# A change to a kernel

A Trainium2 kernel in raw Bass. Each change is traced through the code before it is run; then its result is given, and at the end why.

## The inputs

From the reference program:

~~~python
kernel_name = 'mk_adaln_d2_jaxref_r8_86e89a'
~~~

The reference program's inputs, by name, type and shape:

~~~text
L0_attn_x: float32 [4, 512, 256]
L0_attn_lora_start_indices: int32 [4]
L0_attn_Wq: float32 [256, 256]
L0_attn_Aq: float32 [4, 16, 256]
L0_attn_Bq: float32 [4, 256, 16]
L0_attn_Wk: float32 [256, 256]
L0_attn_Ak: float32 [4, 16, 256]
L0_attn_Bk: float32 [4, 256, 16]
L0_attn_Wv: float32 [256, 256]
L0_attn_Av: float32 [4, 16, 256]
L0_attn_Bv: float32 [4, 256, 16]
L0_attn_Wo: float32 [256, 256]
L0_attn_Ao: float32 [4, 16, 256]
L0_attn_Bo: float32 [4, 256, 16]
L0_ffn_gate_w: float32 [16, 256]
L0_ffn_w_gate: float32 [16, 176, 256]
L0_ffn_w_up: float32 [16, 176, 256]
L0_ffn_w_down: float32 [16, 256, 176]
L0_c: float32 [4, 256]
L0_wmod: float32 [256, 1536]
L1_attn_mask: int32 [2, 1, 256]
L1_attn_in_proj_w: float32 [8512, 256]
L1_attn_conv_w: float32 [4352, 1, 4]
L1_attn_conv_b: float32 [4352]
L1_attn_A_log: float32 [64]
L1_attn_dt_bias: float32 [64]
L1_attn_D: float32 [64]
L1_attn_norm_w: float32 [4096]
L1_attn_out_proj_w: float32 [256, 4096]
L1_ffn_gate_w: float32 [256, 32]
L1_ffn_wg: float32 [32, 256, 96]
L1_ffn_wu: float32 [32, 256, 96]
L1_ffn_wd: float32 [32, 96, 256]
L1_ffn_sg: float32 [256, 192]
L1_ffn_su: float32 [256, 192]
L1_ffn_sd: float32 [192, 256]
L1_c: float32 [4, 256]
L1_wmod: float32 [256, 1536]
~~~

## The kernel

This version passes the check below. Parts that the changes do not touch are left out, as marked.

~~~python
from contextlib import ExitStack
import numpy as np
import concourse.bass as bass
from concourse import mybir
FP32 = mybir.dt.float32
F32R = mybir.dt.float32r
BF16 = mybir.dt.bfloat16
I32 = mybir.dt.int32
U32 = mybir.dt.uint32
ALU = mybir.AluOpType
ACT = mybir.ActivationFunctionType
AX = mybir.AxisListType
P = 128
D = 256
KD = D // P
GROUPS = 4
SEQ = 512
TT = SEQ // P
HEADS, DK = 16, 16
SLOT = 64
RANK, LORAS = 16, 4
EPS = 1e-5
NEG = -3.0e38
SSM_HEADS, SSM_P, SSM_N = 64, 64, 128
INNER = SSM_HEADS * SSM_P
FT = INNER // P
TAPS = 4
E0, TOP0, I0 = 16, 2, 176
E1, TOP1, I1, SHARED = 32, 6, 96, 192
NT = GROUPS * TT
TOKENS = GROUPS * SEQ
ROW = D + 2
Q0 = (TOKENS * TOP0 + E0 * (P - 1)) // P
Q1 = (TOKENS * TOP1 + E1 * (P - 1)) // P
SPREAD = 3
class Tally:
    def __init__(self, sem, base=0):
        self.sem, self.n, self.turn, self.each = sem, base, None, 0
    def add(self, ins):
        self.n += 1
        ins.then_inc(self.sem, 1)
    def now(self):
        return self.n if self.turn is None else self.turn * self.each + self.n
    def enter(self, turn, each):
        self.turn, self.each, self.first = turn, each, self.n
    def leave(self, turns):
        assert self.n - self.first == self.each, (self.n - self.first, self.each)
        self.turn, self.n = None, self.first + turns * self.each
def build(nc, io, order=("attn", "moe0", "ssm", "moe1")):
    ctx = ExitStack()
    with ctx:
        program(nc, io, ctx, order)
def program(nc, io, ctx, order):
    def sb(name, shape, dt=FP32, where=ctx):
        return where.enter_context(nc.sbuf_tensor(name, shape, dt))
    sems = {}
    def sem(name):
        if name not in sems:
            sems[name] = ctx.enter_context(nc.semaphore(name))
        return sems[name]
    bank = [ctx.enter_context(nc.psum_tensor(f"bank{i}", [P, 512], FP32)) for i in range(8)]
# ... lines 62 to 67 left out
    zero_r = sb("zero_r", [P, 512], BF16)
    ones_c = sb("ones_c", [P, 1])
    iota_e = sb("iota_e", [P, E1])
    stats = sb("stats", [P, GROUPS * TT, 6])
    mv = sb("mv", [P, GROUPS * TT, 2])
    rs = sb("rs", [P, 4, GROUPS * TT])
    xn = sb("xn", [P, TT, D])
    h32 = sb("h32", [P, KD, SEQ])
# ... lines 76 to 86 left out
    xs = [nc.dram_tensor(f"sorted_rows{l}", (q * P, ROW), FP32).ap() for l, q in enumerate((Q0, Q1))]
    wi_split = nc.dram_tensor("in_weights_split", (FT, P, 2, 2 * D), FP32).ap()
    wo_kept = nc.dram_tensor("out_weights_normed", (FT, P, D), FP32).ap()
    sums_kept = nc.dram_tensor("running_sums", (GROUPS * FT, 2 * SEQ), FP32).ap()
    sums = [[nc.dram_tensor(f"expert_sums{l}_{a}", (TOKENS + P, D), FP32).ap() for a in range(SPREAD)]
# ... lines 92 to 99 left out
        def __init__(self, e, name, chain):
            self.e, self.name, self.meet = e, name, Tally(met)
            self.own = Tally(chain) if chain is not None else None
            self.calls = {stage: Tally(None) for stage in ("norm",)}
            self.passes, self.waited = sem("waits_passed_" + name), False
        def together(self):
            if self.waited:
                self.passed()
            self.e.drain().then_inc(met, 1)
            self.meet.n += 4
            self.e.wait_ge(met, self.meet.now())
            self.passed()
        def passed(self):
            self.e.sem_inc(self.passes, 1)
            self.waited = False
        def step(self, ins):
            self.own.add(ins)
            self.e.wait_ge(self.own.sem, self.own.now())
            self.waited = True
        def call(self, stage):
            self.calls[stage].n += 1
            return self.calls[stage].now()
        def enter(self, turn, meets, steps, calls):
            self.meet.enter(turn, 4 * meets)
            for stage, tally in self.calls.items():
                tally.enter(turn, calls[stage])
            if self.own is not None:
                self.own.enter(turn, steps)
        def leave(self, turns):
            self.meet.leave(turns)
            for tally in self.calls.values():
                tally.leave(turns)
            if self.own is not None:
                self.own.leave(turns)
# ... lines 134 to 136 left out
    def norm_dve(v, b, layer, meanwhile=None, last=None):
# ... lines 138 to 145 left out
        v.e.wait_ge(s_dve, v.own.now())
        v.e.tensor_scalar(rs[:, 0, 0:TT], mv[:, 0:TT, 1], EPS, None, ALU.add).then_inc(n_var, 1)
        v.e.wait_ge(n_root, c)
        rsqrt_dve(v, TT)
        for i in range(TT):
            v.e.tensor_scalar(xn[:, i, :], x[:, bass.ds(b * TT + i, 1), :], mv[:, i, 0:1],
                              rs[:, 2, i:i + 1], ALU.subtract, ALU.mult).then_inc(n_rows, 1)
        if meanwhile:
            meanwhile()
# ... lines 155 to 167 left out
    def modulation(b, layer, half, k):
        return (mod_t[:, layer, 3 * half + 1, k, bass.ds(b, 1)], mod_t[:, layer, 3 * half + 0, k, bass.ds(b, 1)])
    def rsqrt_dve(v, n):
        v.step(v.e.reciprocal(rs[:, 2, 0:n], rs[:, 1, 0:n]))
        v.step(v.e.tensor_tensor(rs[:, 3, 0:n], rs[:, 0, 0:n], rs[:, 2, 0:n], ALU.mult))
        v.step(v.e.tensor_tensor(rs[:, 3, 0:n], rs[:, 3, 0:n], rs[:, 2, 0:n], ALU.mult))
        v.step(v.e.tensor_scalar(rs[:, 3, 0:n], rs[:, 3, 0:n], -0.5, 1.5, ALU.mult, ALU.add))
        v.step(v.e.tensor_tensor(rs[:, 2, 0:n], rs[:, 2, 0:n], rs[:, 3, 0:n], ALU.mult))
    def norm_act(a, b, layer, last=None):
        c = a.call("norm")
        hb_hi = mixer_rows[layer][0]
        a.e.wait_ge(n_var, c)
        a.e.activation(rs[:, 1, 0:TT], rs[:, 0, 0:TT], ACT.Sqrt).then_inc(n_root, 1)
        a.e.wait_ge(n_turned, c)
        for k in range(KD):
# ... lines 183 to 190 left out
    def norm_pe(t):
        c = t.call("norm")
        for i in range(TT):
            t.e.wait_ge(n_rows, c * TT + (i + 1 - TT))
            for k in range(KD):
                mm = t.e.transpose(bank[k][:, i * P:(i + 1) * P], xn[:, i, k * P:(k + 1) * P], ident[:, :])
        mm.then_inc(n_turned, 1)
        t.together()
    def norm_pool(g):
        g.call("norm")
        g.together()
    NORM_MEETS, NORM_STEPS = 1, TT * 2 + 5 + KD
    def token_major(banks, i):
        return banks[i // 2][:, (i % 2) * D:(i % 2 + 1) * D]
# ... lines 205 to 218 left out
    TAIL_MEETS, TAIL_STEPS = 1, 2 * TT
    ONE_GROUP = {"norm": 1}
# ... lines 221 to 244 left out
    FEATURES = [0, 1, 3, 4]
    FEATURE_BANK = [bank[0], bank[7]]
    GATE_BANKS = [(bank[1], bank[2]), (bank[3], bank[4]), (bank[5], bank[6]), (bank[1], bank[2])]
    MOD_UNITS = [("features", 0), ("gate", 0), ("gate", 1), ("features", 1), ("gate", 2), ("gate", 3)]
    def setup_sync(e):
        small = [(ct[:, :, :, :], io["ct"]), (gwf[:, :, :], io["gw"]), (ident[:, :], io["ident"]),
                 (ident_b[:, :], io["ident_b"]), (iota_e[:, :], io["iota_e"]), (tri_b[:, :], io["tri_b"]),
                 (iota_q[:, :], io["iota_q"]), (steps[:, :], io["steps"]), (tok[:, :], io["tok"]),
                 (blank[:, :], io["blank"])]
        assert SETUP_IN == 16 * len(small)
        for dst, src in small:
            e.dma_start(dst, src).then_inc(s_in, 16)
        for layer in range(2):
            e.dma_start(wmod[:, layer, :, :], io[f"wmod{layer}"]).then_inc(s_wmod[layer], 16)
        e.dma_start(x[:, :, :], io["x"].rearrange("b (i p) d -> p (b i) d", p=P)).then_inc(s_x_in, 16)
    SETUP_IN = 16 * 10
    SETUP_MEETS = 1
    def setup_dve(v):
        e = v.e
        v.own.add(e.memset(zero_b[:, :], 0.0))
        v.own.add(e.memset(zero_r[:, :], 0.0))
        v.own.add(e.memset(ones_c[:, :], 1.0))
        v.own.add(e.memset(ones_e[:, :], 1.0))
        v.own.add(e.memset(ones_b[:, :], 1.0))
# ... lines 269 to 274 left out
        for k in range(KD):
            e.tensor_copy(csb[:, k, :, :, :],
                          cs[:, k, :, :].unsqueeze(3).broadcast_to([P, 2, GROUPS, P])).then_inc(c_read, 1)
        for unit, (what, n) in enumerate(MOD_UNITS):
            if what == "features":
# ... lines 280 to 310 left out
    def setup_pool(g):
        g.together()
# ... lines 313 to 337 left out
    QKV = 3 * D
# ... lines 339 to 368 left out
    PER_GROUP, WKEPT = FT // GROUPS, 3
    s_atn = sem("attention_in")
    s_blank = [sem(f"scratch_blank{l}") for l in range(2)]
    BLANK = 16 * (1 + SPREAD)
    ATN_IN = 16 * 8
# ... lines 374 to 376 left out
    PROJ = (0, 6)
# ... lines 378 to 380 left out
    QOFF = [0, 128, 384, 768]
    UNITS = [[(3, 0)], [(0, 0), (2, 128)], [(1, 0)]]
    TUNITS = [[(0, 0)], [(1, 0), (3, 384)], [(2, 0)]]
    KOFF = {0: 0, 1: 512, 3: 896, 2: 1024}
    TOFF = [(0, 512), (512, 512), (1024, 256)]
    def attn_sync(e, over):
        loads = [(wt[:, :, :], io["wt"]), (la[:, :, :], io["la"]), (lb[:, :, :], io["lb"]),
                 (starts_i[:, :], io["starts"].rearrange("(o n) -> o n", o=1).broadcast_to([LORAS * RANK, LORAS])),
                 (own_id[:, :], io["own_id"]), (bnum[:, :, :], io["bnum"]), (trig[:, :, :, :], io["trig"]),
                 (mask_a[:, :], io["mask_a"])]
# ... lines 391 to 395 left out
        def blank_rows(layer, q):
            e.dma_start(xs[layer].rearrange("(q p) c -> p q c", p=P),
                        blank[:, :].unsqueeze(1).broadcast_to([P, q, ROW])).then_inc(s_blank[layer], 16)
        def blank_sums(layer):
            for a in range(SPREAD):
                e.dma_start(sums[layer][a].rearrange("(r p) d -> p r d", p=P),
                            blank[:, 0:D].unsqueeze(1).broadcast_to([P, NT + 1, D])).then_inc(s_blank[layer], 16)
        def load(f):
            u = f % 2
            if f >= 2:
                e.wait_ge(s_wlo, f - 1)
            e.dma_start(w_raw[:, u, 0:2 * D], io["wi"][f, :, :]).then_inc(s_wraw[u], 16)
            e.dma_start(w_raw[:, u, 2 * D:3 * D], io["wo"][f, :, :]).then_inc(s_wraw[u], 16)
# ... lines 409 to 424 left out
    def attn_dve(v):
# ... lines 426 to 429 left out
        v.step(e.tensor_tensor(cnt[:, :, :], bnum[:, :, :],
                               starts[:, :].unsqueeze(1).broadcast_to([LORAS * RANK, GROUPS, LORAS]), ALU.is_ge))
        v.step(e.tensor_reduce(pick[:, :], cnt[:, :, :], AX.X, ALU.add))
        v.step(e.tensor_scalar(pick[:, :], pick[:, :], -1.0, 0.0, ALU.add, ALU.max))
# ... lines 434 to 436 left out
        with e.Fori(0, GROUPS) as b:
# ... lines 438 to 440 left out
            def effective():
                e.wait_ge(w_ba, b + 1)
                for k in range(KD):
                    for n in range(2):
                        last = e.tensor_tensor(we[:, k, n * 512:(n + 1) * 512], bank[2 + 2 * k + n][:, :],
                                               wt[:, k, n * 512:(n + 1) * 512], ALU.add)
                last.then_inc(w_sum, 1)
            def effective_low():
                e.wait_ge(w_high, b + 1)
                v.own.add(e.tensor_tensor(we_lo[:, :, :], we[:, :, :], we_hi[:, :, :].bitcast(FP32), ALU.subtract))
            norm_dve(v, b, 0, effective, effective_low)
            for i in range(TT):
                g = b * TT + i
                qk = bank[PROJ[i % 2]][:, :].rearrange("p (h f two) -> p h f two", f=DK // 2, two=2)
                cos = trig[:, 0, i, :].unsqueeze(1).broadcast_to([P, 2 * HEADS, DK // 2])
                sin = trig[:, 1, i, :].unsqueeze(1).broadcast_to([P, 2 * HEADS, DK // 2])
                e.wait_ge(s_qkv, g + 1)
                e.wait_ge(s_dve, v.own.now())
# ... lines 459 to 490 left out
            for i in range(TT):
                src = bank[i][:, :].rearrange("p (h s) -> p h s", s=32)[:, :, 0:DK]
                v.own.add(e.tensor_tensor(on[:, i, :].rearrange("p (h s) -> p h s", s=DK), src,
                                          rsum[:, :, i:i + 1].broadcast_to([P, HEADS, DK]), ALU.mult))
            v.together()
            v.together()
# ... lines 497 to 504 left out
    def attn_evac(e, b, h, who):
        for u in ((0, 2), (1,))[who]:
            n = 3 * h + u
            e.wait_ge(s_turn, b * (3 * HEADS) + n + 1)
            if h >= 2:
                e.wait_ge(s_pv, b * HEADS + h - 1)
            off, size = TOFF[u]
            src, dst = bank[3 + u][:, 0:size], pt[:, h % 2, off:off + size]
            if who == 0:
                e.tensor_copy(dst, src).then_inc(s_ptev, 1)
            else:
                e.activation(dst, src, ACT.Copy).then_inc(sem("probs_out_act"), 1)
    ATTN_MEETS = NORM_MEETS + 1 + 2 + 2 + 1 + TAIL_MEETS
    ATTN_STEPS = (NORM_STEPS + 1 + 1 + TT * (2 + 1 + 3) + 1 + TT + KD
                  + TAIL_STEPS)
    def attn_act(a):
        e = a.e
        hb_hi, hb_lo = mixer_rows[0]
        with e.Fori(0, GROUPS) as b:
            a.enter(b, ATTN_MEETS, 0, ONE_GROUP)
            def effective_high():
                e.wait_ge(w_sum, b + 1)
                e.activation(we_hi[:, :, :], we[:, :, :], ACT.Copy).then_inc(w_high, 1)
            norm_act(a, b, 0, effective_high)
            def values(i):
                e.wait_ge(s_qkv, b * TT + i + 1)
                e.activation(vv[:, i, :, 0:DK], bank[PROJ[i % 2] + 1][:, 0:D].rearrange("p (h s) -> p h s", s=DK),
                             ACT.Copy).then_inc(s_vout, 1)
# ... lines 533 to 545 left out
            for h in range(HEADS):
                if h >= 2:
                    e.wait_ge(s_turn, b * (3 * HEADS) + 3 * (h - 1))
                for u, unit in enumerate(UNITS):
                    e.wait_ge(s_max, b * (3 * HEADS) + 3 * h + u + 1)
                    for q, col in unit:
                        w = P * (q + 1)
                        last = e.activation(pp[:, h % 2, QOFF[q]:QOFF[q] + w], bank[u][:, col:col + w], ACT.Exp,
                                            bias=nmax[:, h, q:q + 1], accum_out=ssum[:, h, q:q + 1])
                    last.then_inc(s_exp, 1)
# ... lines 556 to 570 left out
    def attn_out(e, b, g):
        e.wait_ge(s_pv, b * HEADS + 4 * g + 4)
        e.activation(ot[:, g, :], bank[6 + g % 2][:, :], ACT.Copy).then_inc(s_otev, 1)
# ... lines 574 to 701 left out
        def __init__(self, name, total):
            self.sem, self.base = sem(name), reached.get(name, 0)
            reached[name] = self.base + total
        def __call__(self, n):
            return self.sem, self.base + n
    def signal(name, total):
        return Signal(name, total)
    def experts(layer):
        name = f"experts{layer}"
        NE, TOP, F, Q = ((E0, TOP0, I0, Q0), (E1, TOP1, I1, Q1))[layer]
        SH = (0, NT)[layer]
        UNITS_ALL = SH + Q
        FW = (I0, SHARED)[layer]
        CD = (2, 1)[layer]
        FP = (P, I1)[layer]
        LOADED, TURNED, YIELDED, HALF = 8, 3, 5, NT // 2
# ... lines 718 to 747 left out
        WLOADS = 4
        LOADS = 2 * WLOADS + (2 if SH else 0)
        steps_of = ["LOGITS"] + ["SHIFTED"] * (layer == 0) + [
            "PROBS", "MASK", "RANK", "OWNER_COLUMN", "OWNER_ROW", "OWNER"]
        after = {what: n + 1 for n, what in enumerate(steps_of)}
# ... lines 753 to 765 left out
        B_T, B_G, B_A, B_Y = (bank[0], bank[1]), (bank[2], bank[3]), (bank[4], bank[5]), (bank[6], bank[7])
        def added(e, q):
            e.wait_ge(*s_add[q % SPREAD](16 * (q // SPREAD + 1)))
# ... lines 769 to 789 left out
        def pe(t):
            e = t.e
            def turn(b):
                e.wait_ge(*s_rows(b + 1))
                if b >= 2:
                    e.wait_ge(*s_ht(KD * (b - 1)))
                for i in range(TT):
                    for k in range(KD):
                        mm = e.transpose(bank[4 + 2 * (b % 2) + k][:, i * P:(i + 1) * P],
                                         xn_of[b % 2][:, i, k * P:(k + 1) * P], ident[:, :])
                mm.then_inc(s_turned.sem, 1)
# ... lines 801 to 823 left out
            for i in range(NT - 1):
                e.matmul(bank[3][:, (i + 1) * NE:n].rearrange("p (i e) -> p i e", e=NE), ones_b[:, :],
                         mask[:, i:i + 1, :].broadcast_to([P, NT - 1 - i, NE]), start=False, stop=(i == NT - 2),
                         skip_group_check=True)
            for i in range(NT):
# ... lines 829 to 836 left out
            def turn_tile(n):
                q = n - SH
                e.wait_ge(*s_xt[q % LOADED](16 * (q // LOADED + 1)))
                if q >= 2:
                    e.wait_ge(*s_xT(q - 1))
                for k in range(KD):
                    mm = e.transpose(B_T[q % 2][:, k * P:(k + 1) * P], xt[:, q % LOADED, k * P:(k + 1) * P],
                                     ident[:, :])
                mm.then_inc(s_t.sem, 1)
# ... lines 846 to 860 left out
            def turn_hidden(n):
                e.wait_ge(*s_act(n + 1))
                if n >= 2:
                    e.wait_ge(*s_aT(n - 1))
                if n < SH or CD == 2:
                    f = SHARED if n < SH else F
                    e.transpose(B_A[n % 2][:, 0:P], act_t[:, n % 2, 0:P], ident[:, :])
                    mm = e.transpose(B_A[n % 2][:, P:2 * P], act_t[:, n % 2, f - P:f], ident[:, :])
                else:
                    mm = e.transpose(B_A[n % 2][0:F, 0:P], act_t[:, n % 2, 0:F], ident[:, :])
                mm.then_inc(s_at.sem, 1)
# ... lines 872 to 897 left out
        def act(a):
            e = a.e
            e.wait_ge(*s_var(1))
            e.activation(rs[:, 1, :], rs[:, 0, :], ACT.Sqrt).then_inc(s_root.sem, 1)
            for b in range(GROUPS):
                e.wait_ge(*s_turned(b + 1))
# ... lines 904 to 907 left out
            if layer == 0:
                e.wait_ge(*s_route(after["SHIFTED"]))
                e.activation(pr, pr, ACT.Exp).then_inc(s_route.sem, 1)
            else:
                e.wait_ge(*s_route(after["LOGITS"]))
                e.activation(pr, flat_rows(bank[2][:, 0:NT * NE]), ACT.Exp, scale=-1.0).then_inc(s_route.sem, 1)
            for pair in range(NT // 2):
                e.wait_ge(*s_back(pair + 1))
                e.activation(rows[:, 2 * pair:2 * pair + 2, 0:D],
                             bank[pair % 2][:, :].rearrange("p (i d) -> p i d", i=2), ACT.Copy).then_inc(s_rowed.sem, 1)
            def turned_out(n):
                q = n - SH
                e.wait_ge(*s_t(q + 1))
                if q >= TURNED:
                    e.wait_ge(*s_gu(n - TURNED + 1))
                e.activation(xT[:, q % TURNED, :, :], B_T[q % 2][:, 0:D].rearrange("p (k t) -> p k t", k=KD),
                             ACT.Copy).then_inc(s_xT.sem, 1)
            def tanh(n):
                f = SHARED if n < SH else F
                e.wait_ge(*s_gu(n + 1))
                if n >= 2:
                    e.wait_ge(*s_sg(n - 1))
                e.activation(th[:, n % 2, 0:f], B_G[n % 2][:, 0:f], ACT.Tanh, scale=0.5).then_inc(s_th.sem, 1)
            def yielded(n):
                q = n - SH
                e.wait_ge(*s_y(n + 1))
                if q >= YIELDED:
                    added(e, q - YIELDED)
                e.activation(yo[:, q % YIELDED, :], B_Y[n % 2][:, 0:D], ACT.Identity,
                             scale=xt[:, q % LOADED, D:D + 1]).then_inc(s_yo.sem, 1)
# ... lines 938 to 970 left out
        def dve(v):
# ... lines 972 to 978 left out
            e.wait_ge(s_dve, v.own.now())
            e.tensor_scalar(rs[:, 0, :], mv[:, :, 1], EPS, None, ALU.add).then_inc(s_var.sem, 1)
            e.wait_ge(*s_root(1))
            rsqrt_dve(v, NT)
            for b in range(GROUPS):
                if b >= 2:
                    e.wait_ge(*s_turned(b - 1))
                for i in range(b * TT, (b + 1) * TT):
                    last = e.tensor_scalar(xn_of[b % 2][:, i - b * TT, :], x[:, i, :], mv[:, i, 0:1],
                                           rs[:, 2, i:i + 1], ALU.subtract, ALU.mult)
                last.then_inc(s_rows.sem, 1)
            def every(col):
                return col.unsqueeze(2).broadcast_to([P, NT, NE])
            if layer == 0:
                logits = flat_rows(bank[2][:, 0:NT * NE])
# ... lines 994 to 1012 left out
            v.step(e.tensor_copy(top_f[:, :, :], top_i[:, :, :]))
            everyone = iota_e[:, 0:NE].unsqueeze(1).broadcast_to([P, NT, NE])
            for j in range(TOP):
                v.own.add(e.tensor_tensor(eqs[:, j, :, :], everyone,
                                          top_f[:, :, j:j + 1].broadcast_to([P, NT, NE]), ALU.is_equal))
            e.wait_ge(s_dve, v.own.now())
            for j in range(1, TOP):
# ... lines 1020 to 1027 left out
            v.step(e.tensor_scalar(wsum[:, 1, :], wsum[:, 1, :], 0.5, None, ALU.mult))
            e.tensor_tensor(tw[:, :, :], top[:, :, :], wsum[:, 1, :].unsqueeze(2).broadcast_to([P, NT, 8]),
                            ALU.mult).then_inc(s_tw.sem, 1)
            e.wait_ge(*s_route(after["RANK"]))
            v.step(e.tensor_tensor(over_steps, bank[4][:, 0:NE].unsqueeze(2).broadcast_to([P, NE, NT]),
                                   steps[:, :].unsqueeze(1).broadcast_to([P, NE, NT]), ALU.is_gt))
            v.step(e.tensor_reduce(ntile[:, 0:NE], over_steps, AX.X, ALU.add))
            v.step(e.tensor_tensor_scan(ended[:, 0:NE], ones_e[:, 0:NE], ntile[:, 0:NE], 0.0, ALU.mult, ALU.add))
            v.step(e.tensor_tensor(began[:, 0:NE], ended[:, 0:NE], ntile[:, 0:NE], ALU.subtract))
            v.step(e.scalar_tensor_tensor(out=place, in0=began[:, 0:NE].unsqueeze(1).broadcast_to([P, NT, NE]),
                                          scalar=float(P), in1=flat_rows(bank[3][:, 0:NT * NE]), op0=ALU.mult,
                                          op1=ALU.add))
# ... lines 1040 to 1049 left out
            def hidden(n):
                f = SHARED if n < SH else F
                e.wait_ge(*s_th(n + 1))
                e.scalar_tensor_tensor(out=sg[:, n % 2, 0:f], in0=th[:, n % 2, 0:f], scalar=1.0,
                                       in1=B_G[n % 2][:, 0:f], op0=ALU.add, op1=ALU.mult).then_inc(s_sg.sem, 1)
                e.wait_ge(*s_sg(n + 1))
                if n >= 2:
                    e.wait_ge(*s_at(n - 1))
                e.tensor_tensor(act_t[:, n % 2, 0:f], sg[:, n % 2, 0:f], B_G[n % 2][:, f:2 * f],
                                ALU.mult).then_inc(s_act.sem, 1)
            def turned_out(n):
                e.wait_ge(*s_at(n + 1))
                if n >= 2:
                    e.wait_ge(*s_y(n - 1))
                if n < SH or CD == 2:
                    e.tensor_copy(aT[:, n % 2, :, :].rearrange("p c t -> p (c t)"),
                                  B_A[n % 2][:, 0:2 * P]).then_inc(s_aT.sem, 1)
                else:
                    e.tensor_copy(aT[0:F, n % 2, 0, :], B_A[n % 2][0:F, 0:P]).then_inc(s_aT.sem, 1)
            def shared(n):
                e.wait_ge(*s_y(n + 1))
                tmp = picked_rows[:, n % 2, :]
                v.step(e.scalar_tensor_tensor(out=tmp, in0=B_Y[n % 2][:, 0:D], scalar=0.5,
                                              in1=gates[:, gate, n // TT, :], op0=ALU.mult, op1=ALU.mult))
                e.tensor_tensor(x[:, n, :], x[:, n, :], tmp, ALU.add).then_inc(s_sh.sem, 1)
            for s in range(-2, UNITS_ALL + 1):
                if 0 <= s + 1 < UNITS_ALL:
                    hidden(s + 1)
                if 0 <= s < UNITS_ALL:
                    turned_out(s)
                if 0 <= s - 1 < SH:
                    shared(s - 1)
            if SH:
                e.wait_ge(*s_sh(SH))
            for b in range(GROUPS):
                e.wait_ge(*s_got[b](16 * SPREAD))
                total = got[:, b, 0, :, :]
                for a in range(1, SPREAD):
                    v.step(e.tensor_tensor(total, total, got[:, b, a, :, :], ALU.add))
                v.step(e.tensor_tensor(total, total, gates[:, gate, b:b + 1, :].broadcast_to([P, TT, D]), ALU.mult))
                rows_b = x[:, b * TT:(b + 1) * TT, :]
                last = e.tensor_tensor(rows_b, rows_b, total, ALU.add)
                if layer == 1:
                    last.then_inc(s_final, 1)
            v.together()
        picked_rows = xn[:, 0:2, :]
        return (sync, act, pool, dve, pe), 4
    first_experts = experts(0)
    cw = sb("cw", [P, FT + 2, TAPS + 1])
    dsk = sb("dsk", [P, FT])
    a_neg = sb("a_neg", [P, 2])
    dtb = sb("dtb", [P, 2])
    mix, start, stream = ExitStack(), ExitStack(), ExitStack()
    NC, NB, U, BACK = TT, GROUPS * FT, 4, 4
    h_hi = sb("h_hi", [P, KD, TOKENS], F32R, where=mix)
    h_lo = sb("h_lo", [P, KD, TOKENS], F32R, where=mix)
    g_mat = sb("g_mat", [P, GROUPS, NC, P], where=mix)
    b_tok = sb("b_tok", [P, GROUPS, NC - 1, P], where=mix)
    c_t = sb("c_t", [P, GROUPS, NC - 1, P], where=mix)
    cum_tok = sb("cum_tok", [P, NC, 2, NB], where=mix)
    dt_tok = sb("dt_tok", [P, NC, 2, NB], where=mix)
    dec_tok = sb("dec_tok", [P, NC - 1, 2, NB], where=mix)
    e_tok = sb("e_tok", [P, NC - 1, 2, NB], where=mix)
    e_in = sb("e_in", [P, 2, NB, NC - 1], where=mix)
    wi = sb("wi", [P, U, 2, 2 * D], where=mix)
    wo = sb("wo", [P, 2, D], where=mix)
    wb = sb("wb", [P, 4, D], where=start)
    wb_hi = sb("wb_hi", [P, 4, D], F32R, where=start)
    wb_lo = sb("wb_lo", [P, 4, D], F32R, where=start)
    last_f = sb("last_f", [P, P], where=start)
    last_r = sb("last_r", [P, P], F32R, where=start)
    reset = sb("reset", [P, SEQ], where=start)
    dt_u = sb("dt_u", [P, 2, 2, SEQ], where=start)
    dt_v = sb("dt_v", [P, 2, 2, SEQ], where=start)
    dt_t = sb("dt_t", [P, 2, 2, SEQ], where=start)
    bc = sb("bc", [P, 2, 2, SEQ], where=start)
    th_bc = sb("th_bc", [P, 2, SEQ], where=start)
    ct_hi = sb("ct_hi", [P, NC, SSM_HEADS], F32R, where=start)
    ct_lo = sb("ct_lo", [P, NC, SSM_HEADS], F32R, where=start)
    keep = sb("keep", [P, SEQ], BF16, where=start)
    start.close()
    cv = sb("cv", [P, 2, SEQ], where=stream)
    thx, thg = sb("thx", [P, SEQ], where=stream), sb("thg", [P, SEQ], where=stream)
    xc = sb("xc", [P, U, SEQ], where=stream)
    sgt = sb("sgt", [P, U, SEQ], where=stream)
    l_mat = sb("l_mat", [P, U, 2, SEQ], where=stream)
    xdt = sb("xdt", [P, U, NC, P], where=stream)
    xdec = sb("xdec", [P, NC - 1, P], where=stream)
    st = sb("st", [P, 2, NC - 1, P], where=stream)
    y_off = sb("y_off", [P, NC - 1, P], where=stream)
    yd = sb("yd", [P, SEQ], where=stream)
    yg = sb("yg", [P, 2, SEQ], where=stream)
    sq = sb("sq", [P, SEQ], where=stream)
    m_mat = outs[:, :, :].rearrange("p (s h) t -> p s h t", s=2)
    total = gates[:, 0, :, :]
    sq_sum = gates[:, 1, :, :].rearrange("p (s a) d -> p s (a d)", s=2)
    stream.close()
    mix.close()
    s_ssm = sem("mixer_in")
    s_wi = [sem(f"in_weights_in{u}") for u in range(U)]
    s_wo = [sem(f"out_weights_in{u}") for u in range(2)]
    s_lb = [sem(f"running_in{u}") for u in range(U)]
    SSM_IN = 16 * 8
    SSM_MEETS = 2
    h32_of = (h32, outs[:, 2:4, :])
    p_var, p_root, p_rows, p_turned, p_high = [signal(n, count) for n, count in (
        ("variance", 1), ("root", 1), ("rows", GROUPS), ("turned", GROUPS), ("modulated", KD * GROUPS))]
    (p_full, p_low, g_wb, g_proj, g_dt, g_bias, g_abs, g_log, g_taps,
     g_tanh, g_cum, g_bc, g_turned, g_bc_out, g_ct, g_last, g_last_used, g_dec, g_out, g_masked) = [
        sem("mixer_" + n) for n in (
            "full", "low", "start_weights", "projected",
            "dt_in", "bc_bias", "minus_abs", "log", "bc_taps", "bc_tanh", "running_sums", "bc",
            "sums_turned", "bc_products", "sums_split", "last_sums", "last_sums_used", "decays", "start_out", "products_masked")]
    def mixer_rows_pe(e, b):
        e.wait_ge(*p_rows(b + 1))
        if b >= 2:
            e.wait_ge(p_full, KD * (b - 1))
            e.wait_ge(*p_high(KD * (b - 1)))
        for i in range(TT):
            for k in range(KD):
                mm = e.transpose(bank[4 + 2 * (b % 2) + k][:, i * P:(i + 1) * P],
                                 xn_of[b % 2][:, i, k * P:(k + 1) * P], ident[:, :])
        mm.then_inc(p_turned.sem, 1)
    def start_pe(e):
        def project(b):
            e.wait_ge(p_low, KD * (b + 1))
            if b == 0:
                e.wait_ge(g_wb, 3)
            for n, w in enumerate((2, 3, 0, 1)):
                if b and n == 0:
                    e.wait_ge(g_dt, 2 * b)
                if b and n == 2:
                    e.wait_ge(g_taps, b)
                m = 0
                for k in range(KD):
                    for l, r in ((wb_hi, h_hi), (wb_hi, h_lo), (wb_lo, h_hi)):
                        mm = e.matmul(bank[n][:, :], l[:, w, k * P:(k + 1) * P], r[:, k, b * SEQ:(b + 1) * SEQ],
                                      start=(m == 0), stop=(m == 3 * KD - 1))
                        m += 1
                mm.then_inc(g_proj, 1)
        def turn_sums(b):
            s = b % 2
            e.wait_ge(g_cum, b + 1)
            if b:
                e.wait_ge(g_out, 3 * b)
                e.wait_ge(g_ct, b)
                e.wait_ge(g_last_used, b)
            for c in range(NC):
                cols = slice(c * P, (c + 1) * P)
                for hh in range(2):
                    hc = slice((c * 2 + hh) * FT, (c * 2 + hh + 1) * FT)
                    e.transpose(bank[5][:, hc], dt_v[0:FT, s, hh, cols], ident[0:FT, 0:FT])
                    mm = e.transpose(bank[4][:, hc], dt_t[0:FT, s, hh, cols], ident[0:FT, 0:FT])
            mm.then_inc(g_turned, 1)
        def products(b):
            s = b % 2
            e.wait_ge(g_bc, b + 1)
            if b:
                e.wait_ge(g_out, 3 * b)
                e.wait_ge(g_masked, b)
            for c in range(NC):
                cols = slice(c * P, (c + 1) * P)
                e.matmul(bank[7][:, cols], bc[:, s, 0, cols], bc[:, s, 1, cols], start=True, stop=True)
            for c in range(NC - 1):
# ... lines 1214 to 1216 left out
        def last_sums(b):
            e.wait_ge(g_ct, b + 1)
            e.wait_ge(g_out, 3 * b + 1)
            n = NC * SSM_HEADS
            e.matmul(bank[4][:, n:2 * n], last_r[:, :], ct_hi[:, :, :].rearrange("p c h -> p (c h)"), start=True,
                     stop=False)
            e.matmul(bank[4][:, n:2 * n], last_r[:, :], ct_lo[:, :, :].rearrange("p c h -> p (c h)"), start=False,
                     stop=True).then_inc(g_last, 1)
# ... lines 1225 to 1240 left out
    def start_act(e):
        e.wait_ge(s_ssm, SSM_IN)
        e.activation(wb_hi[:, :, :], wb[:, :, :], ACT.Copy).then_inc(g_wb, 1)
        e.activation(a_neg[:, :], a_neg[:, :], ACT.Exp).then_inc(g_wb, 1)
        e.wait_ge(*p_var(1))
        e.activation(rs[:, 1, :], rs[:, 0, :], ACT.Sqrt).then_inc(p_root.sem, 1)
        def high(b):
            e.wait_ge(*p_turned(b + 1))
            for k in range(KD):
                scale, shift = modulation(b, 1, 0, k)
                if k == 1:
                    e.wait_ge(p_full, KD * b + 1)
                e.activation(h_hi[:, k, b * SEQ:(b + 1) * SEQ], bank[4 + 2 * (b % 2) + k][:, :], ACT.Identity,
                             bias=shift, scale=scale).then_inc(p_high.sem, 1)
# ... lines 1255 to 1268 left out
        def softplus(b):
            s = b % 2
            e.wait_ge(g_abs, 2 * b + 1)
            e.activation(dt_v[:, s, :, :], dt_v[:, s, :, :], ACT.Exp).then_inc(g_abs, 1)
            e.wait_ge(g_abs, 2 * b + 2)
            e.activation(dt_v[:, s, :, :], dt_v[:, s, :, :], ACT.Ln, bias=1.0).then_inc(g_log, 1)
        def tanh(b):
            e.wait_ge(g_taps, b + 1)
            if b:
                e.wait_ge(g_bc, b)
            for n in range(2):
                e.activation(th_bc[:, n, :], bc[:, b % 2, n, :], ACT.Tanh, scale=0.5).then_inc(g_tanh, 1)
        def tables(b):
# ... lines 1282 to 1291 left out
            e.activation(e_in[:, :, heads, 1:NC - 1],
                         bank[4][:, n:2 * n].rearrange("p (c h f) -> p h f c", c=NC, h=2)[:, :, :, 1:NC - 1],
                         ACT.Exp).then_inc(g_last_used, 1)
            e.activation(e_tok[:, :, :, heads],
                         cum_tok[:, 1:NC, :, heads], ACT.Exp)
            e.activation(dec_tok[:, :, :, heads], dec_tok[:, :, :, heads], ACT.Exp)
        high(0)
        high(1)
# ... lines 1300 to 1311 left out
    def start_dve(v):
# ... lines 1313 to 1320 left out
        e.wait_ge(s_dve, v.own.now())
        e.tensor_scalar(rs[:, 0, :], mv[:, :, 1], EPS, None, ALU.add).then_inc(p_var.sem, 1)
        e.wait_ge(g_wb, 2)
        e.tensor_tensor(wb_lo[:, :, :], wb[:, :, :], wb_hi[:, :, :].bitcast(FP32), ALU.subtract).then_inc(g_wb, 1)
# ... lines 1325 to 1329 left out
        def rows(b):
            if b >= 2:
                e.wait_ge(*p_turned(b - 1))
            for i in range(b * TT, (b + 1) * TT):
                last = e.tensor_scalar(xn_of[b % 2][:, i - b * TT, :], x[:, i, :], mv[:, i, 0:1],
                                       rs[:, 2, i:i + 1], ALU.subtract, ALU.mult)
            last.then_inc(p_rows.sem, 1)
        def full(b):
            e.wait_ge(*p_turned(b + 1))
            if b >= 2:
                e.wait_ge(p_low, KD * (b - 1))
            for k in (1, 0):
                if k == 0:
                    e.wait_ge(*p_high(KD * b + 1))
                scale, shift = modulation(b, 1, 0, k)
                e.tensor_scalar(h32_of[b % 2][:, k, :], bank[4 + 2 * (b % 2) + k][:, :], scale, shift, ALU.mult,
                                ALU.add).then_inc(p_full, 1)
        def minus_abs(b):
            s = b % 2
            e.wait_ge(g_dt, 2 * (b + 1))
            e.scalar_tensor_tensor(out=dt_v[:, s, :, :], in0=dt_u[:, s, :, :], scalar=-1.0, in1=dt_u[:, s, :, :],
                                   op0=ALU.mult, op1=ALU.min).then_inc(g_abs, 1)
# ... lines 1352 to 1364 left out
        def sums(b):
            s = b % 2
            e.wait_ge(g_log, b + 1)
            v.step(e.scalar_tensor_tensor(out=dt_t[:, s, :, :], in0=dt_u[:, s, :, :], scalar=0.0,
                                          in1=dt_v[:, s, :, :], op0=ALU.max, op1=ALU.add))
            for hh in range(2):
                v.own.add(e.tensor_scalar(dt_u[:, s, hh, :], dt_t[:, s, hh, :], a_neg[:, hh:hh + 1], None, ALU.mult))
            e.wait_ge(s_dve, v.own.now())
            for hh in range(2):
                last = e.tensor_tensor_scan(dt_v[:, s, hh, :], reset[:, :], dt_u[:, s, hh, :], 0.0, ALU.mult, ALU.add)
            last.then_inc(g_cum, 1)
        def silu(b):
            e.wait_ge(g_tanh, 2 * (b + 1))
            for w in range(2):
                last = e.scalar_tensor_tensor(out=bc[:, b % 2, w, :], in0=th_bc[:, w, :], scalar=1.0,
                                              in1=bc[:, b % 2, w, :], op0=ALU.add, op1=ALU.mult)
            last.then_inc(g_bc, 1)
# ... lines 1382 to 1394 left out
        def decays(b):
            s, n, heads = b % 2, NC * SSM_HEADS, slice(b * FT, (b + 1) * FT)
            e.wait_ge(g_last, b + 1)
            e.tensor_tensor(dec_tok[:, :, :, heads],
                            bank[4][:, n:2 * n].rearrange("p (c h f) -> p c h f", c=NC, h=2)[:, 0:NC - 1, :, :],
                            cum_tok[:, 0:NC - 1, :, heads],
                            ALU.subtract).then_inc(g_dec, 1)
# ... lines 1402 to 1421 left out
    def start_pool(e):
        for b in range(GROUPS):
            for k in range(KD):
                cols = slice(b * SEQ, (b + 1) * SEQ)
                e.wait_ge(p_full, KD * (b + 1))
                e.wait_ge(*p_high(KD * b + k + 1))
                e.tensor_tensor(h_lo[:, k, cols], h32_of[b % 2][:, k, :], h_hi[:, k, cols].bitcast(FP32),
                                ALU.subtract).then_inc(p_low, 1)
# ... lines 1430 to 1436 left out
    PSZ, PSX, PO, PT, PY = bank[2], (bank[3], bank[4]), bank[5], bank[6], bank[7]
    def done(g, each=1):
        return each * g + (each + BACK)
# ... lines 1440 to 1454 left out
        def run(b, it, u):
            step(en, [Tile(b, it, u, back) for back in range(BACK + 1)])
# ... lines 1457 to 1467 left out
    def mixer_sync(e, over):
# ... lines 1469 to 1476 left out
        def weights(f, slot):
            e.dma_start(wi[:, slot, :, :], wi_split[f, :, :, :]
                        .rearrange("o p a n -> p (o a) n")).then_inc(s_wi[slot], 16)
# ... lines 1480 to 1488 left out
        def step(_, tiles):
            w = tiles[0]
            if w.live:
# ... lines 1492 to 1495 left out
                e.dma_start(l_mat[:, w.four, :, :].rearrange("p h t -> p (h t)"),
                            sums_kept[bass.ds(w.g, 1), :].broadcast_to([P, 2 * SEQ])).then_inc(s_lb[w.four], 16)
            w = tiles[4]
            if w.live:
# ... lines 1500 to 1505 left out
        def project(w, dst, base, sem_done):
            n = 0
            for k in range(KD):
                cols = slice(base + k * P, base + (k + 1) * P)
                tok = slice(w.b * SEQ, (w.b + 1) * SEQ)
                hi, lo = [wi[:, w.four, part, cols].bitcast(F32R) for part in range(2)]
                for l, r in ((hi, h_hi), (hi, h_lo), (lo, h_hi)):
                    mm = e.matmul(dst[:, :], l, r[:, k, tok], start=(n == 0), stop=(n == 3 * KD - 1))
                    n += 1
            mm.then_inc(sem_done, 1)
# ... lines 1516 to 1564 left out
            for i in range(TT):
                mm = e.matmul(token_major((bank[0], bank[1]), i), yg[:, w.two, i * P:(i + 1) * P], wo[:, w.two, :],
                              start=False, stop=w.end, skip_group_check=True)
            mm.then_inc(s_o, 1)
    def mixer_pe_between(t, b):
        e = t.e
        e.wait_ge(s_evac, 2 * (b + 1))
        e.wait_ge(s_acc, done(b * FT + FT - 1))
        for i in range(TT):
            mm = e.matmul(bank[0][:, i:i + 1], sq_sum[:, b % 2, i * P:(i + 1) * P], ones_c[:, :], start=True, stop=True)
        mm.then_inc(s_ones, 1)
        if b + 1 < GROUPS:
            e.wait_ge(t_var, b + 1)
            for o in range(KD):
                e.matmul(bank[o][:, :], zero_b[:, :], zero_r[:, :], start=True, stop=False, skip_group_check=True)
    def mixer_act_step(a, tiles):
        e = a.e
        w = tiles[3]
        if w.live:
            e.wait_ge(s_off, done(w.g))
            e.wait_ge(s_y, done(w.g - 1))
            for c in range(NC - 1):
                for hh in range(2):
                    rows = slice(hh * SSM_P, (hh + 1) * SSM_P)
                    last = e.activation(y_off[:, c, rows], PO[:, c * P + hh * SSM_P:c * P + (hh + 1) * SSM_P],
                                        ACT.Identity, scale=e_tok[:, c, hh, bass.ds(w.g, 1)])
            last.then_inc(s_offs, 1)
        w = tiles[1]
        if w.live:
            e.wait_ge(s_lb[w.four], 16 + w.loaded_i)
            for hh in range(2):
                for c in range(NC):
                    part = l_mat[:, w.four, hh, c * P:(c + 1) * P]
                    last = e.activation(part, part, ACT.Relu, bias=cum_tok[:, c, hh, bass.ds(w.g, 1)], scale=-1.0)
            last.then_inc(s_diff, 1)
        w = tiles[0]
        if w.live:
            e.wait_ge(s_x, done(w.g))
            e.wait_ge(s_xc, done(w.g - 2))
            e.activation(cv[:, w.two, :], PSX[w.two][:, :], ACT.Identity, bias=cw[:, bass.ds(w.f, 1), TAPS],
                         scale=cw[:, bass.ds(w.f, 1), TAPS - 1]).then_inc(s_cv, 1)
        w = tiles[1]
        if w.live:
            e.wait_ge(s_diff, done(w.g))
            e.activation(l_mat[:, w.four, :, :], l_mat[:, w.four, :, :], ACT.Exp, scale=-1.0).then_inc(s_l, 1)
        w = tiles[4]
        if w.live:
            e.wait_ge(s_yg, done(w.g))
            e.wait_ge(s_acc, done(w.g - 1))
            e.activation(sq[:, :], yg[:, w.two, :], ACT.Square).then_inc(s_sq, 1)
        w = tiles[0]
        if w.live:
            e.wait_ge(s_tap, done(w.g, 3))
            e.wait_ge(s_xc, done(w.g - 1))
            e.activation(thx[:, :], cv[:, w.two, :], ACT.Tanh, scale=0.5).then_inc(s_thx, 1)
        w = tiles[0]
        if w.live:
            e.wait_ge(s_z, done(w.g))
            e.wait_ge(s_sg, done(w.g - 1))
            e.activation(thg[:, :], PSZ[:, :], ACT.Tanh, scale=0.5).then_inc(s_thz, 1)
    def mixer_act_between(a, b):
        e = a.e
        e.wait_ge(s_o, done(b * FT + FT - 1))
        if b:
            e.wait_ge(s_tailed, b)
        for o in range(KD):
            e.activation(total[:, 2 * o:2 * o + 2, :], bank[o][:, :].rearrange("p (i d) -> p i d", i=2),
                         ACT.Copy).then_inc(s_evac, 1)
        e.wait_ge(t_var, b + 1)
        e.activation(rs[:, 1, 0:TT], rs[:, 0, 0:TT], ACT.Sqrt).then_inc(t_root, 1)
    def mixer_dve_step(v, tiles):
        e = v.e
        w = tiles[2]
        if w.live:
            e.wait_ge(s_ss, done(w.g))
            e.wait_ge(s_off, done(w.g - 2))
            e.tensor_copy(st[:, w.two, 0, :], PT[:, 0:P]).then_inc(s_st, 1)
            for c in (1, 2):
                e.wait_ge(s_st, done(w.g, 3) + (c - 3))
                for hh in range(2):
                    cols = slice(hh * SSM_P, (hh + 1) * SSM_P)
                    last = e.scalar_tensor_tensor(out=st[:, w.two, c, cols], in0=st[:, w.two, c - 1, cols],
                                                  scalar=e_in[:, hh, bass.ds(w.g, 1), c],
                                                  in1=PT[:, c * P + hh * SSM_P:c * P + (hh + 1) * SSM_P],
                                                  op0=ALU.mult, op1=ALU.add)
                last.then_inc(s_st, 1)
        w = tiles[2]
        if w.live:
            mult_decay(v, w)
        w = tiles[1]
        if w.live:
            e.wait_ge(s_t, done(w.g))
            e.wait_ge(s_y, done(w.g - U))
            e.tensor_tensor(xdt[:, w.four, :, :].rearrange("p c (h f) -> p c h f", h=2),
                            PT[:, :].rearrange("p (c h f) -> p c h f", c=NC, h=2),
                            dt_tok[:, :, :, bass.ds(w.g, 1)].broadcast_to([P, NC, 2, SSM_P]),
                            ALU.mult).then_inc(s_xdt, 1)
        w = tiles[0]
        if w.live:
            e.wait_ge(s_cv, done(w.g))
            for n in range(1, TAPS):
                if n > 1:
                    e.wait_ge(s_tap, done(w.g, 3) + (n - 1 - 3))
                e.scalar_tensor_tensor(out=cv[:, w.two, n:SEQ], in0=PSX[w.two][:, 0:SEQ - n],
                                       scalar=cw[:, bass.ds(w.f, 1), TAPS - 1 - n], in1=cv[:, w.two, n:SEQ],
                                       op0=ALU.mult, op1=ALU.add).then_inc(s_tap, 1)
        w = tiles[3]
        if w.live:
            e.wait_ge(s_y, done(w.g))
            e.wait_ge(s_yg, done(w.g - 1))
            e.scalar_tensor_tensor(out=yd[:, :], in0=xc[:, w.four, :], scalar=dsk[:, bass.ds(w.f, 1)], in1=PY[:, :],
                                   op0=ALU.mult, op1=ALU.add).then_inc(s_yd, 1)
        w = tiles[0]
        if w.live:
            e.wait_ge(s_thx, done(w.g))
            e.wait_ge(s_yd, done(w.g - U))
            e.scalar_tensor_tensor(out=xc[:, w.four, :], in0=thx[:, :], scalar=1.0, in1=cv[:, w.two, :],
                                   op0=ALU.add, op1=ALU.mult).then_inc(s_xc, 1)
        w = tiles[0]
        if w.live:
            e.wait_ge(s_thz, done(w.g))
            e.wait_ge(s_yg, done(w.g - U))
            e.scalar_tensor_tensor(out=sgt[:, w.four, :], in0=thg[:, :], scalar=1.0, in1=PSZ[:, :],
                                   op0=ALU.add, op1=ALU.mult).then_inc(s_sg, 1)
    def mult_decay(v, w):
        v.e.wait_ge(s_l, done(w.g))
        v.e.wait_ge(s_y, done(w.g - 2))
        v.e.tensor_tensor(m_mat[:, w.two, :, :], l_mat[:, w.four, :, :],
                          g_mat[:, w.b, :, :].rearrange("p c l -> p (c l)").unsqueeze(1).broadcast_to([P, 2, SEQ]),
                          ALU.mult).then_inc(s_m, 1)
    def mixer_dve_between(v, b):
        e = v.e
        e.wait_ge(s_ones, b + 1)
        e.tensor_scalar(rs[:, 0, 0:TT], bank[0][:, 0:TT], 1.0 / (4 * INNER), EPS, ALU.mult,
                        ALU.add).then_inc(t_var, 1)
        e.wait_ge(t_root, b + 1)
        rsqrt_dve(v, TT)
        v.step(e.tensor_scalar(rnorm[:, :], rs[:, 2, 0:TT], 0.5, None, ALU.mult))
        e.wait_ge(s_evac, 2 * (b + 1))
        for i in range(TT):
            v.own.add(e.scalar_tensor_tensor(out=total[:, i, :], in0=total[:, i, :], scalar=rnorm[:, i:i + 1],
# ... lines 1706 to 1710 left out
    def mixer_pool_step(q, tiles):
        e = q.e
        w = tiles[1]
        if w.live:
            e.wait_ge(s_xdt, done(w.g))
            e.wait_ge(s_ss, done(w.g - 1))
            e.tensor_tensor(xdec[:, :, :].rearrange("p c (h f) -> p c h f", h=2),
                            xdt[:, w.four, 0:NC - 1, :].rearrange("p c (h f) -> p c h f", h=2),
                            dec_tok[:, :, :, bass.ds(w.g, 1)].broadcast_to([P, NC - 1, 2, SSM_P]),
                            ALU.mult).then_inc(s_xdec, 1)
        w = tiles[4]
# ... lines 1722 to 1732 left out
    def mixer_pool_between(q, b):
        e = q.e
        if b + 1 < GROUPS:
            if b:
                e.wait_ge(s_ones, b)
            e.memset(sq_sum[:, (b + 1) % 2, :], 0.0).then_inc(s_zeroed, 1)
            e.wait_ge(s_zeroed, b + 2)
    def mixer_pe(t):
        for s in (s_x, s_z, s_t, s_ss, s_off, s_y, s_o):
            t.e.drain().then_inc(s, BACK)
        start_pe(t.e)
        t.together()
        mixer_stream(t, mixer_pe_step, mixer_pe_between)
        t.together()
    def mixer_act(a):
        for s in (s_cv, s_thx, s_thz, s_diff, s_l, s_sq, s_offs):
            a.e.drain().then_inc(s, BACK)
        start_act(a.e)
        a.together()
        mixer_stream(a, mixer_act_step, mixer_act_between)
        a.together()
    def mixer_dve(v):
        for s in (s_tap, s_xc, s_sg, s_m, s_xdt, s_st, s_yd):
            v.e.drain().then_inc(s, BACK)
        start_dve(v)
        v.together()
        v.e.drain().then_inc(g_masked, 1)
        mixer_stream(v, mixer_dve_step, mixer_dve_between)
        v.together()
    def mixer_pool(q):
        for s in (s_xdec, s_yg, s_acc):
            q.e.drain().then_inc(s, BACK)
        start_pool(q.e)
        q.e.memset(sq_sum[:, 0, :], 0.0).then_inc(s_zeroed, 1)
        q.together()
        mixer_stream(q, mixer_pool_step, mixer_pool_between)
        q.together()
# ... lines 1770 to 1776 left out
    def _(sync):
        setup_sync(sync)
        for name in order:
            stages[name][0][0](sync, begins[name])
        for b in range(GROUPS):
            sync.wait_ge(s_final, b + 1)
            sync.dma_start(io["out"][b].rearrange("(i p) d -> p i d", p=P),
                           x[:, b * TT:(b + 1) * TT, :]).then_inc(s_out, 16)
        sync.wait_ge(s_out, 16 * GROUPS)
    @block.scalar
    def _(scalar):
        a = Engine(scalar, "act", s_act)
        setup_act(a)
        for name in order:
            stages[name][0][1](a)
    @block.gpsimd
    def _(pool):
        g = Engine(pool, "pool", None)
        setup_pool(g)
        for name in order:
            stages[name][0][2](g)
    @block.vector
    def _(vector):
        v = Engine(vector, "dve", s_dve)
        setup_dve(v)
        for name in order:
            stages[name][0][3](v)
    @block.tensor
    def _(pe):
        t = Engine(pe, "pe", None)
        setup_pe(t)
        for name in order:
            stages[name][0][4](t)
def bf16_bits(table):
    return (table.astype(np.float32).view(np.uint32) >> 16).astype(np.uint16)
def layout(i):
# ... lines 1813 to 1819 left out
    o["ident_b"] = bf16_bits(np.eye(P))
    o["iota_e"] = np.broadcast_to(np.arange(E1, dtype=np.float32), (P, E1))
    part = np.arange(P)
    o["tri_b"] = bf16_bits((part[:, None] < part[None, :]) * 1.0)
    o["iota_q"] = part.astype(np.float32).reshape(P, 1)
    o["steps"] = np.broadcast_to(np.arange(NT, dtype=np.float32) * P, (P, NT))
    o["tok"] = (np.arange(NT)[None, :] * P + part[:, None]).astype(np.int32)
    blank = np.zeros((P, ROW), np.float32)
# ... lines 1828 to 1834 left out
    o["own_id"] = np.repeat(np.arange(LORAS, dtype=np.float32), RANK).reshape(-1, 1)
    o["bnum"] = np.broadcast_to(np.arange(GROUPS, dtype=np.float32)[None, :, None], (LORAS * RANK, GROUPS, LORAS))
    inv = (np.float32(10000.0) ** (-np.arange(0, DK, 2, dtype=np.float32) / np.float32(DK))).astype(np.float32)
    ang = (np.arange(SEQ, dtype=np.float32)[:, None] * inv[None, :]).astype(np.float32)
# ... lines 1839 to 1847 left out
    by_parity = lambda a: np.tile(a.reshape(FT, 2, *a.shape[1:]), (4, 1) + (1,) * (a.ndim - 1))
# ... lines 1849 to 1855 left out
    o["wb"] = np.stack([*rows(win[2 * INNER:2 * INNER + 2 * SSM_N]), *rows(by_parity(dt_rows).transpose(1, 0, 2).reshape(2 * P, D))],
                       axis=1)
    o["last_f"] = np.broadcast_to((row == P - 1).astype(f32)[:, None], (P, P))
    o["reset"] = np.broadcast_to((np.arange(SEQ) % P != 0).astype(f32), (P, SEQ))
    o["keep"] = bf16_bits(np.tile(np.where(row[None, :] < row[:, None], 0.0, 0.25), (1, TT)))
    cat = np.concatenate
    def gate_up(g, u):
        return cat([g, u], axis=-1).reshape(*g.shape[:-2], KD, P, -1)
    def down(w):
        f = w.shape[-2]
        second = w[..., f - P:, :].copy()
        second[..., 0:2 * P - f, :] = 0.0
        return np.stack([w[..., 0:P, :], second], axis=-3)
# ... lines 1869 to 1876 left out
def kernel(**inputs):
# ... lines 1878 to 1881 left out
    io = {k: nc.dram_tensor("in_" + k, a.shape, mybir.dt.from_np(a.dtype), kind="ExternalInput").ap()
          for k, a in arrays.items()}
    out = (GROUPS, SEQ, D)
    io["out"] = nc.dram_tensor("out_x", out, FP32, kind="ExternalOutput").ap()
# ... lines 1886 to 1892 left out
~~~

## The check

Each version is built for the chip and then run in the instruction-level simulator with its race detector on. The run must end, and the outputs must be finite and agree with the reference within bounds. A version can fail by a data race, a semaphore race, a deadlock, NaN or inf, wrong values, a read of memory that it has not written, or a refusal by the build. The simulator fills memory that was never written with NaN and refuses most reads of bytes that still belong to an earlier tile.

## Change 1, to the kernel above

~~~diff
--- before.py
+++ after.py
@@ -1632,6 +1632,7 @@
                          ACT.Copy).then_inc(s_evac, 1)
         e.wait_ge(t_var, b + 1)
         e.activation(rs[:, 1, 0:TT], rs[:, 0, 0:TT], ACT.Sqrt).then_inc(t_root, 1)
+        e.activation(rs[:, 3, 0:TT], ones_c[:, 0:1].broadcast_to([P, TT]), ACT.Exp)
     def mixer_dve_step(v, tiles):
         e = v.e
         w = tiles[2]
~~~

### Trace

1. The diff has one hunk, in `mixer_act_between`. It appends an ACT instruction `e.activation(rs[:, 3, 0:TT], ones_c[:, 0:1].broadcast_to([P, TT]), ACT.Exp)` after the Sqrt that carries `.then_inc(t_root, 1)`. It writes `rs` row 3, columns 0 to 3 (TT = 4), reads `ones_c` (SBUF, [P, 1]), and increments no semaphore.

2. Operand legality. The output `rs[:, 3, 0:TT]` is [128, 4] FP32 in SBUF. The input is a [128, 1] slice broadcast along the free dimension to [128, 4], a step of 0. Other instructions broadcast size-1 columns this way, for example `rsum[:, :, i:i + 1].broadcast_to([P, HEADS, DK])`. ACT reads and writes SBUF, and Exp is used elsewhere on this engine. The shapes agree, so nothing here calls for a refusal.

3. Who writes `ones_c`? `setup_dve` has `v.own.add(e.memset(ones_c[:, :], 1.0))`. `SETUP_MEETS = 1` and `setup_pool` calls `g.together()`, so all engines meet after setup. PE reads the same tile later, in `mixer_pe_between`. The read finds initialized memory, and exp(1) is finite.

4. Who else uses `rs` row 3? `rsqrt_dve(v, n)` does: its second step writes `rs[:, 3, 0:n]` as row 0 times row 2, its third and fourth rewrite it, and its fifth reads it into row 2. With n = TT this is columns 0 to 3, exactly the bytes of the new write.

5. When does DVE run that? In `mixer_dve_between`: `e.wait_ge(t_root, b + 1)`, then `rsqrt_dve(v, TT)`. The wait is met by the Sqrt's increment. The new Exp stands after the Sqrt on ACT and increments nothing.

6. Trace b = 0. DVE writes row 0 and increments `t_var` to 1. ACT passes `e.wait_ge(t_var, b + 1)`, runs the Sqrt, and `t_root` reaches 1 at its completion. From here two streams are free: ACT runs the Exp into `rs[:, 3, 0:4]`; DVE runs the reciprocal into row 2, then the multiply into row 3. Is there an edge between Exp and that multiply? DVE's steps wait only on `s_dve`, which DVE increments itself. ACT waits on nothing of DVE's after the Sqrt in this function. Neither direction is ordered.

7. Could an earlier edge cover it? The increment is attached to the Sqrt, so it publishes the Sqrt's completion and not that of a later instruction. The Trainium skill's overview says the engines run in parallel and synchronize only through semaphores. An order by ACT's queue therefore says nothing to DVE about the Exp.

8. Could a later edge cover it? For the Exp to follow DVE's last use, ACT would need to wait before it; the Exp directly follows the Sqrt. For the Exp to precede the multiply, DVE would need to wait on something ACT signals after the Exp. The lines of `mixer_dve_between` printed between the `t_root` wait and the first steps are contiguous: the wait, then `rsqrt_dve`, whose body is fully printed. No such wait exists. The left-out lines 1706 to 1710 come after these accesses.

9. Middle and last trips, b = 1 and b = 3: the same pair occurs, with `t_root` at 2 and 4. Any later meeting orders only later uses of the row.

10. What is the effect on timing and values? By the skill's ScalarE page an ACTIVATE costs roughly 186 ns plus a little for four elements, and a switch from Sqrt's set to Exp's adds about 2.7 µs. DVE meanwhile does short [128, 4] operations. The Exp's write of e could then land in the middle of row 3's chain or after it. Were it to land between step 2 and step 5 the norm would be wrong, but the race is present whether or not the values change.

11. Deadlock and semaphore counts: the new instruction increments nothing and adds no wait, so `t_root`, `s_evac` and the `Tally` counts keep their values. No semaphore race follows. No PSUM bank is touched, and no space is allocated.

12. Weighing: the one fault is a write-write and write-read conflict on `rs[:, 3, 0:4]` between ACT's Exp and DVE's `rsqrt_dve`, unordered on every schedule in each group. Wrong values are possible but depend on timing, so they rank below. The forecast is that the race detector reports a data race on `rs` first.

Verdict before the run: it fails with a data race (chance of passing: 3 in 100).

### Result

The version failed with a data race.

~~~text
RaceCondition: Single-core race (core 0)
WRITE(rs) without proper synchronization with prior op WRITE(rs) which is Activation instruction #1332, but this WRITE is only synchronized with Activation instructions through #1331.
Prior Instruction I-2994 : ACT Activation out=[dt.float32@rs_set+48:[[64, 128], [1, 4]]] in=[dt.float32@ones_c_set:[[1, 128], [0, 4]], 0, 1, 0] func=ActivationFunctionType.Exp 
Current Instruction I-10376 : DVE TensorTensor wait:S[dve_chain]>=437 out=[dt.float32@rs_set+48:[[64, 128], [1, 4]]] in=[dt.float32@rs_set:[[64, 128], [1, 4]], dt.float32@rs_set+32:[[64, 128], [1, 4]]] op=AluOpType.mult  update:S[dve_chain]++1
~~~

## Trying a fix

Step 6 found this. Message: DVE's `TensorTensor`, writing `rs` at +48 (row 3, columns 0 to 3), is synchronized only through #1331; the Exp is #1332. The prefetch needs bytes outside `rsqrt_dve(v, TT)`'s four columns; columns `TT:2 * TT` need no extra wait.

~~~diff
--- before.py
+++ after.py
@@ -1633,5 +1633,5 @@
         e.wait_ge(t_var, b + 1)
         e.activation(rs[:, 1, 0:TT], rs[:, 0, 0:TT], ACT.Sqrt).then_inc(t_root, 1)
-        e.activation(rs[:, 3, 0:TT], ones_c[:, 0:1].broadcast_to([P, TT]), ACT.Exp)
+        e.activation(rs[:, 3, TT:2 * TT], ones_c[:, 0:1].broadcast_to([P, TT]), ACT.Exp)
     def mixer_dve_step(v, tiles):
         e = v.e
~~~

The Exp now writes elements 52 to 55, which `rsqrt_dve(v, TT)` never touches. The wide users, `rsqrt_dve(v, NT)` in the experts and likely in `start_dve`, are separated from the Exp by `together()`, in which ACT and DVE both drain. Successive Exps are ordered through the stream's semaphores. No count, wait or allocation changes. The left-out lines are the remaining risk: one might use these columns, which seems unlikely. Chance of passing: 93 in 100.

The patched version passed the check.

The run confirms that moving the output four columns along row 3 clears the reported race; the patched version was not run on a chip. The patch cures the fault and gives up nothing: the Exp stays right after the Sqrt, with no added wait. The forecast guessed at a left-out line of `start_dve` for a wide `rsqrt_dve`; the one in the experts is printed. Its order of successive Exps rests on `mixer_stream`, whose definition is not printed. No other printed place needs mending.

## Why change 1 failed

The deciding rule is in the Trainium skill's overview: engines run in parallel and synchronize through semaphores, and unsynced access to the same memory is a real hazard. Before the change the Sqrt, which carries `t_root`, was the last printed ACT access to `rs` in the function, and among the printed lines only DVE touched row 3. A chip is exposed: a late Exp write can replace row 3 before the fifth step reads it, giving a wrong norm. Whether it lands there is a matter of timing, not run.

The trace in hindsight. The forecast was right, and by the true cause. Step 6 decided it, and step 7 says why the increment does not cover the Exp.

Step 3 is loose: "all engines meet after setup". `together` adds `self.meet.n += 4`, so four engines meet; the printed `setup_sync` has no meeting. It also leans on `setup_act` and `setup_pe`, whose definitions are not printed, and on the end of `setup_dve`, which is left out. The read of `ones_c` is not what the message reports, and the patched version, which still reads it, passed.

Steps 4 and 5 hold: the same four columns of row 3, released by the Sqrt's increment.

To carry over. When an instruction is added after the compute instruction that carries a semaphore increment, check whether it reads or writes bytes that the released engine also touches, with at least one of the two writing, before another edge orders them: the increment covers the instruction it is attached to and the compute instructions before it on that engine, not what follows.
